# A change to a kernel

A Trainium2 kernel in Tile. Each change is traced through the code before it is run; then its result is given, and at the end why.

## The inputs

From the reference program:

~~~python
kernel_name = 'mk_conv_preact_d4_conv_nhwc128_8b66a7'
~~~

The reference program's inputs, by name, type and shape:

~~~text
x: float32 [4, 128, 128, 128]
L0_conv_w_off: float32 [72, 128]
L0_conv_b_off: float32 [72]
L0_conv_w_def: float32 [128, 128, 3, 3]
L1_conv_W: float32 [9, 128, 128]
L2_conv_Wself: float32 [128, 128]
L2_conv_Wm: float32 [128, 128]
L2_conv_Wk: float32 [128, 128]
L3_conv_norm_g: float32 [128]
L3_conv_norm_b: float32 [128]
L3_conv_left_w: float32 [128, 128]
L3_conv_left_b: float32 [128]
L3_conv_right_w: float32 [128, 128]
L3_conv_right_b: float32 [128]
L3_conv_lgate_w: float32 [128, 128]
L3_conv_lgate_b: float32 [128]
L3_conv_rgate_w: float32 [128, 128]
L3_conv_rgate_b: float32 [128]
L3_conv_ogate_w: float32 [128, 128]
L3_conv_ogate_b: float32 [128]
L3_conv_onorm_g: float32 [128]
L3_conv_onorm_b: float32 [128]
L3_conv_to_out_w: float32 [128, 128]
L3_conv_to_out_b: float32 [128]
~~~

## The kernel

This version passes the check below. Parts that the changes do not touch are left out, as marked.

~~~python
from contextlib import ExitStack
from itertools import chain
import concourse.bass as bass
import concourse.tile as tile
from concourse import mybir
from concourse.masks import make_identity
from concourse._compat import with_exitstack
F32 = mybir.dt.float32
I32 = mybir.dt.int32
BF16 = mybir.dt.bfloat16
AF = mybir.ActivationFunctionType
ALU = mybir.AluOpType
# ... lines 13 to 15 left out
P = 128
B = 4
S = 128
NG = 4
NK = 9
NL = NK * NG
# ... lines 22 to 24 left out
PADW = S + 2
# ... lines 26 to 28 left out
NQ = 4
DQ = P // NQ
WCAT = 4 * P + P
RY, RX = 3, 4
SY, SX = RY + 2, RX + 2
# ... lines 34 to 39 left out
NYB = S // RY + 1
# ... lines 41 to 44 left out
OW = PADW + 2
# ... lines 46 to 92 left out
    nc.vector.tensor_copy(wide[:, 1], d.unsqueeze(2).to_broadcast([P, NGN, GS]))
    col = psum.tile([P, 2], F32, name="gn_ps2", tag="gn_ps")
    for i in range(2):
        nc.tensor.matmul(
            col[:, i : i + 1], lhsT=wide[:, i].rearrange("p g r -> p (g r)"),
            rhs=c.mean[:, 0:1], start=True, stop=True,
        )
    mvp = work.tile([P, 2], F32, name="gf_mvp")
    nc.vector.tensor_copy(mvp, col)
    return scale_shift(nc, c, keep, mvp[:, 0:1], mvp[:, 1:2], tag)
def gn_part(nc, c, work, keep, psum, stats, tag, at="gn_ps"):
    mv = stats
    mean_ps = psum.tile([P, 1], F32, name="gn_ps3", tag=at)
    nc.tensor.matmul(mean_ps, lhsT=c.gmean, rhs=mv[:, 0:1], start=True, stop=True)
    mean = keep.tile([P, 1], F32, name=f"m_{tag}")
    nc.vector.tensor_copy(mean, mean_ps)
    d = work.tile([P, 1], F32, name="gp_d")
    nc.vector.tensor_tensor(d, mv[:, 0:1], mean, ALU.subtract)
    nc.vector.tensor_tensor(d, d, d, ALU.mult)
    nc.vector.tensor_tensor(d, d, mv[:, 1:2], ALU.add)
    var_ps = psum.tile([P, 1], F32, name="gn_ps4", tag=at)
    nc.tensor.matmul(var_ps, lhsT=c.gmean, rhs=d, start=True, stop=True)
    var = work.tile([P, 1], F32, name="gp_var")
    nc.vector.tensor_copy(var, var_ps)
    return (mean, *scale_shift(nc, c, keep, mean, var, tag))
def gn_steps(nc, c, work, keep, psum, stats, tag, got):
    n = stats.shape[2]
    mv = work.tile([P, NGN, 2], F32, name="gf_mv")
    for g in range(NGN):
        nc.vector.bn_aggr(mv[:, g, :], stats[:, g, :, :].rearrange("p n s -> p (n s)", n=n))
        if g % 8 == 7:
            yield
    mean_bc = psum.tile([P, NGN], F32, name="gn_ps", tag="gn_ps")
    mcol = work.tile([P, NGN], F32, name="gf_mcol")
    nc.vector.tensor_copy(mcol, mv[:, :, 0])
    yield
    nc.tensor.matmul(mean_bc, lhsT=c.mean, rhs=mcol, start=True, stop=True)
    yield
    d = work.tile([P, NGN], F32, name="gf_d")
    nc.vector.tensor_tensor(d, mcol, mean_bc, ALU.subtract)
    nc.vector.tensor_tensor(d, d, d, ALU.mult)
    nc.vector.tensor_tensor(d, d, mv[:, :, 1], ALU.add)
    wide = work.tile([P, 2, NGN, GS], F32, name="gf_wide")
    nc.vector.tensor_copy(wide[:, 0], mcol.unsqueeze(2).to_broadcast([P, NGN, GS]))
    nc.vector.tensor_copy(wide[:, 1], d.unsqueeze(2).to_broadcast([P, NGN, GS]))
    yield
    col = psum.tile([P, 2], F32, name="gn_ps2", tag="gn_ps")
    for i in range(2):
        nc.tensor.matmul(
            col[:, i : i + 1], lhsT=wide[:, i].rearrange("p g r -> p (g r)"),
            rhs=c.mean[:, 0:1], start=True, stop=True,
        )
    yield
    mvp = work.tile([P, 2], F32, name="gf_mvp")
    nc.vector.tensor_copy(mvp, col)
    yield
    got.extend(scale_shift(nc, c, keep, mvp[:, 0:1], mvp[:, 1:2], tag))
    yield
def deform_layer(tc, c, small, x, w_off, b_off, w_def, x1, tabs, offs, offys):
    nc = tc.nc
    RC = 16
    RO = 4
    LOAD_STEPS = 3
    with ExitStack() as ctx:
        wp = ctx.enter_context(tc.tile_pool(name="l0w", bufs=1))
        ps_g = ctx.enter_context(tc.tile_pool(name="l0ps_g", bufs=1, space=PSUM))
        ps_t = ctx.enter_context(tc.tile_pool(name="l0ps_t", bufs=1, space=PSUM))
        ps_v = ctx.enter_context(tc.tile_pool(name="l0ps_v", bufs=2, space=PSUM))
        ps_c = ctx.enter_context(tc.tile_pool(name="l0ps_c", bufs=1, space=PSUM))
        NPY, NPX = RY + 1, RX
        NPH = NPY + NPX
        KS = 3
        keep = ctx.enter_context(tc.tile_pool(name="l0keep", bufs=2))
        one = ctx.enter_context(tc.tile_pool(name="l0one", bufs=1))
        two = ctx.enter_context(tc.tile_pool(name="l0two", bufs=2))
        three = ctx.enter_context(tc.tile_pool(name="l0three", bufs=3))
        woff = wp.tile([P, 2 * NL], F32, name="woff")
        boff = wp.tile([2 * NL, 1], F32, name="boff")
        wdef = wp.tile([P, NK, P], F32, name="wdef")
        wsum = wp.tile([2 * NL, 1], F32, name="wsum")
# ... lines 173 to 179 stand in the diff
        pixels = [wp.tile([P, NXB + 1, CG], F32, name=f"pixels_{i}") for i in range(3)]
        parts = wp.tile([2 * NL, NPART, RO * OW], BF16, name="parts")
        def rims():
            zero = two.tile([P, 2 * SX * P], F32, name="zero", tag="x1c")
            nc.vector.memset(zero, 0.0)
            zoff = zero[0 : 2 * NL - NLY, 0 : NPART * OW].bitcast(BF16)
            zoff = zoff.rearrange("p (n l) -> p n l", n=NPART)
            row = (NXB + 1) * CG
            for b in range(B):
                for ch, r0, n in ((0, CH - 2, 2), (S // CH + 1, 0, 1)):
                    for g in range(NG):
                        nc.scalar.dma_start(
                            tabs[b][ch, g, r0 : r0 + n].rearrange("r s x c -> (r s) (x c)"),
                            zero[0 : n * SX, 0:row],
                        )
                for xb, s0, s1 in ((0, 0, 2), (NXB, 2, SX)):
                    for sx in range(s0, s1):
                        nc.scalar.dma_start(
                            tabs[b][1 : S // CH + 1, :, :, sx, xb, :].rearrange(
                                "h g r c -> (h g r) c"
                            ),
                            zero[0:S, 0:P].rearrange("p (i c) -> p i c", c=CG),
                        )
                rows_ = offs[b].rearrange("(p n) l -> p n l", n=NPART)
                nc.scalar.dma_start(rows_[:, :, 0 : 2 * OW], zoff)
                nc.scalar.dma_start(rows_[:, :, (S + 2) * OW :], zoff)
                for r0 in (0, S + 2):
                    nc.scalar.dma_start(
                        offys[b][:, r0 : r0 + 2].rearrange("p r k c -> p (r k c)"),
                        zero[0 : 2 * NG, 0 : 2 * KS * OW],
                    )
        def tables():
            def lanes(t):
                return t.rearrange("p (g s) -> p g s", s=LG)[:, :, 0:NS].rearrange(
                    "p g (y x) -> p g y x", x=SX
                )
            downi = one.tile([1, RY, LANES], I32, name="downi", tag="rows")
            nc.gpsimd.memset(downi, 0)
            for i in range(RY):
                nc.gpsimd.iota(
                    lanes(downi[:, i]), pattern=[[0, NG], [-1, SY], [0, SX]], base=1 + i,
                    channel_multiplier=0,
                )
            down = one.tile([1, RY, LANES], F32, name="down", tag="rest")
            nc.gpsimd.tensor_copy(down, downi)
            awayi = two.tile([NG, NPH, LANES], I32, name="awayi", tag="x1c")
            nc.gpsimd.memset(awayi, 64)
            for i in range(NPY):
                nc.gpsimd.iota(
                    lanes(awayi[:, i]), pattern=[[0, NG], [1, SY], [0, SX]], base=-1 - i,
                    channel_multiplier=0,
                )
            for i in range(NPX):
                nc.gpsimd.iota(
                    lanes(awayi[:, NPY + i]), pattern=[[0, NG], [0, SY], [1, SX]], base=-1 - i,
                    channel_multiplier=0,
                )
            away = two.tile([NG, NPH, LANES], F32, name="away", tag="x1c")
            nc.gpsimd.tensor_copy(away, awayi)
            nc.gpsimd.affine_select(
                out=away, in_=away, pattern=[[0, NPH], [1, LANES]], compare_op=ALU.is_ge,
                fill=64.0, base=0, channel_multiplier=-LG,
            )
            nc.gpsimd.affine_select(
                out=away, in_=away, pattern=[[0, NPH], [-1, LANES]], compare_op=ALU.is_ge,
                fill=64.0, base=NS - 1, channel_multiplier=LG,
            )
            picks = one.tile([NG, 3, 4, 32], F32, name="picks", tag="rows")
            for i, sign in enumerate((1.0, -1.0, -1.0)):
                nc.gpsimd.memset(picks[:, i], sign)
            for i in range(2):
                first = 1 + NSPLIT * i
                nc.gpsimd.affine_select(
                    out=picks[:, i], in_=picks[:, i], pattern=[[0, 4], [1, 32]],
                    compare_op=ALU.is_ge, fill=0.0, base=-first, channel_multiplier=-NPART,
                )
                nc.gpsimd.affine_select(
                    out=picks[:, i], in_=picks[:, i], pattern=[[0, 4], [-1, 32]],
                    compare_op=ALU.is_ge, fill=0.0, base=first + NSPLIT - 1,
                    channel_multiplier=NPART,
                )
            nc.gpsimd.affine_select(
                out=picks[:, 2], in_=picks[:, 2], pattern=[[0, 4], [-1, 32]],
                compare_op=ALU.is_ge, fill=0.0, base=0, channel_multiplier=0,
            )
            for t in (*places, last):
                nc.gpsimd.memset(t, 1.0)
            for t in (wide, parts):
                nc.gpsimd.memset(t, 0.0)
            yield
            lane_ps = ps_g.tile([LANES, RY], F32, name="lane_ps", tag="gn_ps")
            for i in range(RY):
                nc.tensor.matmul(
                    lane_ps[:, i : i + 1], lhsT=down[:, i], rhs=c.ones[0:1, 0:1],
                    start=True, stop=True,
                )
            nc.vector.tensor_copy(lane_y, lane_ps)
            picks16 = one.tile([NG, 3, P], BF16, name="picks16", tag="ve")
            nc.vector.tensor_copy(picks16, picks.rearrange("g k q r -> g k (q r)"))
            kinds = three.tile([NG, 3, NPH * LANES], BF16, name="kinds", tag="v")
            flat = away.rearrange("g i l -> g (i l)")
            nc.vector.tensor_scalar(kinds[:, 2], flat, 0.0, None, ALU.is_equal)
            nc.vector.scalar_tensor_tensor(
                kinds[:, 0], flat, -1.0, kinds[:, 2], ALU.is_equal, ALU.subtract
            )
            nc.vector.scalar_tensor_tensor(
                kinds[:, 1], flat, 1.0, kinds[:, 0], ALU.is_equal, ALU.add
            )
            nc.vector.tensor_tensor(kinds[:, 1], kinds[:, 1], kinds[:, 2], ALU.subtract)
            to = spread.rearrange("p i l -> p (i l)")
            n = NPH * LANES // 2
            tp = ps_t.tile([P, KS + 1, 512], F32, name="t_ps")
            for h in range(2):
                at = slice(h * n, (h + 1) * n)
                for i in range(3):
                    nc.tensor.matmul(
                        tp[:, h, 0:n], lhsT=picks16[:, i], rhs=kinds[:, i, at],
                        start=i == 0, stop=i == 2,
                    )
                nc.scalar.copy(to[:, at], tp[:, h, 0:n])
            wsum_ps = ps_g.tile([2 * NL, 1], F32, name="wsum_ps", tag="gn_ps")
            nc.tensor.matmul(wsum_ps, lhsT=woff, rhs=c.ones[:, 0:1], start=True, stop=True)
            nc.vector.tensor_copy(wsum, wsum_ps)
            yield
        scales = {}
        def counted(b, dense):
            stats = one.tile([P, NGN, S // RC, 6], F32, name="stats0")
            for r in range(S // RC):
                if dense:
                    xc = three.tile([P, RC, S], F32, name="xc", tag="v")
                else:
                    xc = one.tile([P, RC, S], F32, name="xin")
                nc.sync.dma_start(xc, x[b, :, r * RC : (r + 1) * RC, :])
                for _ in range(1 if dense else LOAD_STEPS):
                    yield
                for g in range(NGN):
                    nc.vector.bn_stats(stats[:, g, r, :], xc[:, :, g * GS : (g + 1) * GS])
                    if g % 8 == 7:
                        yield
            if not dense:
                look_ahead(b)
            got = []
            yield from gn_steps(nc, c, one, keep, ps_g, stats, "x", got)
            _, s, t = got
            across = ps_g.tile([2 * NL, 2, P], F32, name="st_ps", tag="gn_ps")
            for i, v in enumerate((s, t)):
                diag = one.tile([P, P], F32, name=f"diag_{i}")
                nc.vector.tensor_scalar(diag, c.ident, v, None, ALU.mult)
                nc.tensor.matmul(
                    across[:, i], lhsT=c.ones[:, 0 : 2 * NL], rhs=diag, start=True, stop=True
                )
            yield
            st = keep.tile([2 * NL, 2, P], F32, name="st")
            nc.vector.tensor_copy(st, across)
            koff = keep.tile([2 * NL, S], F32, name="koff")
            nc.vector.tensor_scalar(koff, st[:, 1], wsum, boff, ALU.mult, ALU.add)
            scales[b] = (s, t, st, koff)
            yield
        def prepared(b, y0):
# ... lines 339 to 345 stand in the diff
                    rows = one.tile([P, NG, CH, CG], F32, name="rows")
                pt = ps_g.tile([P, RO, P], F32, name="img_ps", tag="gn_ps")
                for i in range(RO):
                    nc.tensor.transpose(pt[:, i], xc[:, h + i, :], c.ident)
                yield
                h0 = h % (2 * RO)
                nc.scalar.activation(
                    rows[:, :, h0 : h0 + RO], pt.rearrange("p r (g c) -> p g r c", g=NG),
                    AF.Identity, bias=t, scale=s,
                )
                if h0:
                    ch = (y0 + h) // CH + 1
                    for q in range(RX):
                        src = rows[q:S:RX].rearrange("x g r c -> x (g r) c")
                        for sx, x0 in ((q + 2, 0), (q - 2, 1)):
                            if sx >= 0:
                                nc.sync.dma_start(
                                    table[ch, :, :, sx, x0 : x0 + NXB, :].rearrange(
                                        "g r x c -> x (g r) c"
# ... lines 365 to 370 stand in the diff
                if h + RO == RC:
                    look_ahead(b)
                yield
                off = wide[:, :, 2 : S + 2]
                nc.vector.tensor_tensor(
                    off, po, st[:, 0].unsqueeze(1).to_broadcast([2 * NL, RO, S]), ALU.mult
                )
                nc.gpsimd.tensor_tensor(
                    off, off, koff.unsqueeze(1).to_broadcast([2 * NL, RO, S]), ALU.add
                )
                yield
                n = (b * S + y0 + h) // RO
                def to(i):
                    return parts[:, i].rearrange("p (r c) -> p r c", c=OW)[:, :, 2 : S + 2]
                def high(t, c0):
                    halves = t.rearrange("p r c -> p (r c)").bitcast(BF16)
                    halves = halves.rearrange("p (r c two) -> p r c two", r=RO, two=2)
                    return halves[:, :, c0 : c0 + S, 1]
                rest = one.tile([2 * NL, RO, S], F32, name="rest")
                nc.scalar.copy(to(0), high(wide, 2))
                nc.gpsimd.tensor_tensor(rest, off, high(wide, 2), ALU.subtract)
                r0 = y0 + h + 2
                for kx in range(KS):
                    nc.sync.dma_start(
                        offys[b][:, r0 : r0 + RO, kx, :],
                        wide[2 * NG * kx : 2 * NG * (kx + 1), :, 2 - kx : 2 - kx + OW],
                    )
                nc.vector.tensor_reduce(ranges[:, 0, n : n + 1], off, AX.XY, ALU.max)
                yield
                nc.vector.tensor_reduce(ranges[:, 1, n : n + 1], off, AX.XY, ALU.min)
                nc.scalar.copy(to(1), high(rest, 0))
                nc.gpsimd.tensor_tensor(to(2), rest, high(rest, 0), ALU.subtract)
                yield
                nc.vector.tensor_scalar(
                    parts[:, NSPLIT:], parts[:, 0:NSPLIT], 0.0, None, ALU.max
                )
                nc.sync.dma_start(
                    offs[b].rearrange("(p n) l -> p n l", n=NPART)[:, :, r0 * OW : (r0 + RO) * OW],
                    parts[NLY:],
                )
                ready[b] = y0 + h + RO
                yield
                yield
        WIDE = (S + 4) * OW
        X0 = (2 * NL - NLY - NL) * NPART
        def shifted(b, first, ky, row, count):
            whole = offs[b]
            return bass.AP(
                whole.tensor, whole.offset + first * WIDE + (row - ky + 2) * OW + 2,
                [[WIDE, NG * NPART], [NG * NPART * WIDE - 1, KS], [1, count]],
            )
        def same_on_lanes(b, g, row):
            whole = offys[b]
            return bass.AP(
                whole.tensor,
                whole.offset + (g * (S + 4) + row + 2) * KS * OW,
# ... lines 427 to 433 stand in the diff
                nc.sync.dma_start(
                    y[q * LG : (q + 1) * LG, 0 : KS - 1].rearrange("p i r k c -> p i (r k c)"),
                    same_on_lanes(b, q, RY * j),
                )
                nc.sync.dma_start(
                    t[32 * q + 1 : 32 * q + KROWS].rearrange("p k r c -> p k (r c)"),
                    shifted(b, first, ky, RY * j, RY * OW),
                )
            if j + 1 == NYB:
                for q in (KS - 1, KS):
                    first, ky = from_[q]
                    nc.sync.dma_start(
                        last[32 * q + 1 : 32 * q + KROWS].rearrange("p k r c -> p k (r c)"),
                        shifted(b, first, ky, PADW - 1, OW),
                    )
            return t
        def load_pixels(b, j):
            t = pixels[(b * NYB + j) % 3]
            p = 0
            while p < SY:
                ch, r = divmod(CH - 2 + RY * j + p, CH)
                n = min(SY - p, CH - r)
                for g in range(NG):
                    l0 = g * LG + p * SX
                    nc.sync.dma_start(
                        t[l0 : l0 + n * SX].rearrange("l x c -> l (x c)"),
                        tabs[b][ch, g, r : r + n].rearrange("r s x c -> (r s) (x c)"),
                    )
                p += n
            return t
        def spread_offsets(src, rows, taps):
            tp = ps_t.tile([P, KS + 1, 512], F32, name="t_ps")
            ph0 = 0 if rows == RY else RY
            for i in range(NPX):
                cs = slice(i, OW, RX)
                for q in (*taps, KS):
                    at = slice(32 * q, 32 * q + KROWS)
                    to = tp[0:LANES, q, 0 : rows * OW].rearrange("p (r c) -> p r c", c=OW)
                    if q < KS:
                        nc.tensor.matmul(
                            to[:, :, cs], lhsT=spread[at, NPY + i, :], rhs=src[at, :, cs],
                            start=True, stop=True,
                        )
                    elif i < rows:
                        nc.tensor.matmul(
                            to[:, i], lhsT=spread[at, ph0 + i, :], rhs=src[at, i],
                            start=True, stop=True,
                        )
            return tp
        def across(n, r):
            t = tent[n % 4][:, 0 : KS - 1, r].rearrange("p k x c -> p k (x c)")
            nc.scalar.activation(t, t, AF.Abs, bias=lane_y[:, r : r + 1])
        def lowered(n):
            t = tent[n % 4][:, 0 : KS - 1]
            nc.vector.tensor_scalar(t, t, 1.0, 0.0, ALU.subtract, ALU.min)
        def tents(tp, m, loaded, rows):
            n = rows * OW
            ty = two.tile([LANES, RY * OW], F32, name="ty")
            nc.scalar.copy(ty[:, 0:n], tp[0:LANES, KS, 0:n])
            tx = tp[0:LANES, 0:KS, 0:n].rearrange("p k (r c) -> p k r c", c=OW)
            if loaded is not None:
                nc.vector.tensor_tensor(loaded, loaded, tx[:, 0 : KS - 1], ALU.mult)
            nc.vector.tensor_tensor(
                m, ty[:, 0:n].rearrange("p (r c) -> p r c", c=OW), tx[:, KS - 1], ALU.mult
            )
        def sample(m, pix, i, rows):
            n = rows * RX
            vp = ps_v.tile([P, 4 * n + 2 * rows], F32, name="v_ps")
            for h in range(5 if i + 1 == NG_X else 4):
                xb = 4 * i + h
                w = RX if xb < NXB else 2
                for g in range(NG):
                    at = slice(g * LG, g * LG + NS)
                    nc.tensor.matmul(
                        vp[g * CG : (g + 1) * CG, h * n : h * n + rows * w].rearrange(
                            "p (k c) -> p k c", c=w
                        ),
                        lhsT=pix[at, xb, :], rhs=m[at, :, RX * xb : RX * xb + w],
                        start=True, stop=True,
                    )
# ... lines 514 to 540 left out
                    to_count.extend(
                        (stats[:, g, y // RC - 1, :], chunk[b][:, :, g * GS : (g + 1) * GS])
                        for g in range(NGN)
                    )
                    nc.sync.dma_start(x1[b, :, y - RC : y, :], chunk[b])
        def count(n):
            for _ in range(min(n, len(to_count))):
                nc.vector.bn_stats(*to_count.pop(0))
        def convolved(b, y0, y1, terms, stats, first, each):
            n = y1 - y0
            xr = one.tile([P, RY, S], F32, name="xres")
            nc.sync.dma_start(xr[:, 0:n], x[b, :, y0:y1, :])
            pc = ps_c.tile([P, RY, S], F32, name="conv_ps")
            todo = [(term, kx) for term in terms for kx in range(3)]
            for m, ((ky, at, v, k0, r0, r1), kx) in enumerate(todo):
                if m >= first and (m - first) % each == 0:
                    yield
                nc.tensor.matmul(
                    pc[:, at : at + r1 - r0, :], lhsT=wdef[:, 3 * ky + kx, :],
                    rhs=v[:, k0 // KS, r0:r1, kx, kx : kx + S],
                    start=m == 0, stop=m + 1 == len(todo),
                )
            yield
            finish(b, y0, y1, pc, xr, stats)
        def terms_of(j, before, now):
            if j == 0:
                return 0, 1, [(2, 0, now, 6, 2, 3), (1, 0, now, 3, 1, 2), (0, 0, now, 0, 0, 1)]
            return RY * j - 2, RY * j + 1, [
                (0, 0, before, 0, 1, 3), (1, 0, before, 3, 2, 3),
                (0, 2, now, 0, 0, 1), (2, 0, now, 6, 0, 3), (1, 1, now, 3, 0, 2),
            ]
        blocks = [(b, j) for b in range(B) for j in range(NYB)]
        norms = [None] * B
        ready = [0] * B
        given = [0] * B
        beside = {"now": None, "ahead": None, "norms": [], "count": 1, "row": (0, 0)}
        def x1_norm(b, stats):
            got = []
            yield from gn_steps(nc, c, one, small, ps_g, stats, f"x1_{b}", got)
            norms[b] = got[1:]
        def next_job():
            b, row = beside["row"]
            nb = next((i for i in range(b, B) if given[i] < S), B)
            lead = (nb - b) * S + (given[nb] if nb < B else 0) - row
            if beside["count"] <= min(nb, B - 1) or (lead > 20 and beside["count"] == b + 1 < B):
                beside["count"] += 1
                return counted(beside["count"] - 1, False)
            if nb < B:
                given[nb] += RC
                return prepared(nb, given[nb] - RC)
            return None
        def look_ahead(b):
            job = next_job()
            if job is not None:
                next(job)
            beside["ahead"] = job
        def step(b, row):
            beside["row"] = (b, row)
            if beside["now"] is None:
                if beside["norms"]:
                    beside["now"] = beside["norms"].pop(0)
                else:
                    beside["now"] = beside["ahead"] or next_job()
                    beside["ahead"] = None
                if beside["now"] is None:
                    return False
            try:
                next(beside["now"])
            except StopIteration:
                beside["now"] = None
            return True
        def need(b, row):
            while ready[b] <= min(row, S - 1):
                step(b, row)
        rows_in = {}
        def spread_row(n, kx):
            return spread_offsets(rows_in[n][:, kx], RY, range(KS))
        def multiply(n, kx, tp):
            t = tent[n % 4][:, :, :, kx]
            tents(tp, t[:, KS - 1], t[:, 0 : KS - 1], RY)
# ... lines 621 to 627 stand in the diff
        nc.scalar.dma_start(woff[:, NLY:], w_off[:, NLY:])
        nc.scalar.dma_start(boff[NLY:], b_off[:, NLY:].rearrange("o n -> n o"))
        for kx in range(KS):
            at = slice(2 * NG * kx, 2 * NG * (kx + 1))
            nc.scalar.dma_start(
                woff[:, at].rearrange("p (i g) -> p i g", g=NG),
                w_off[:, 0:NLY].rearrange("p (i k g) -> p i k g", k=KS, g=NG)[:, :, kx],
            )
            nc.scalar.dma_start(
                boff[at],
                b_off[:, 0:NLY].rearrange("o (i k g) -> i k g o", k=KS, g=NG)[:, kx],
            )
        nc.scalar.dma_start(wdef, w_def)
        beside["now"] = next_job()
        building = tables()
        next(building)
        rims()
        for i, _ in enumerate(counted(0, True)):
            if i == 5:
# ... lines 647 to 664 stand in the diff
            end = j + 1 == NYB
            if end:
                me = one.tile([LANES, KS, 1, OW], F32, name="me")
# ... lines 668 to 677 stand in the diff
                    keep_samples(*vps)
                if i % 2 == 0:
# ... lines 680 to 697 stand in the diff
            if j == 0:
                if b:
                    count(len(to_count))
                    beside["norms"].append(x1_norm(b - 1, stats))
                stats = two.tile([P, NGN, S // RC, 6], F32, name="stats1")
            if not end:
                convs = convolved(b, *terms_of(j, before, v), stats, 3, 2)
            else:
                keep_samples(*vps)
                vps = None
                ve = one.tile([P, 1, 1, KS, PADW], F32, name="ve")
                vek = ve.rearrange("p k r x c -> p (k r x) c")
                for i in range(NG_X):
                    keep_samples(sample(me[:, :, 0], pix, i, KS), vek, i, KS)
                convs = chain(
                    convolved(b, *terms_of(j, before, v), stats, 6, 3),
                    convolved(
                        b, S - 1, S,
                        [(2, 0, ve, 0, 0, 1), (1, 0, v, 3, 2, 3), (0, 0, v, 0, 1, 2)], stats, 3, 6,
                    ),
                )
            before = v
        ends = wp.tile([2 * NL, 2], F32, name="ends")
        nc.vector.tensor_reduce(ends[:, 0:1], ranges[:, 0], AX.X, ALU.max)
        nc.vector.tensor_reduce(ends[:, 1:2], ranges[:, 1], AX.X, ALU.min)
        most = wp.tile([2 * NL, 1], F32, name="most")
        nc.vector.scalar_tensor_tensor(most, ends[:, 1:2], -1.0, ends[:, 0:1], ALU.mult, ALU.max)
        for _ in convs:
            pass
        most_ps = ps_g.tile([1, 2 * NL], F32, name="most_ps", tag="gn_ps")
        nc.tensor.matmul(
            most_ps, lhsT=most, rhs=c.ident[0 : 2 * NL, 0 : 2 * NL], start=True, stop=True
        )
        row = wp.tile([1, 1], F32, name="most_row")
        nc.vector.tensor_reduce(row, most_ps, AX.X, ALU.max)
        nc.vector.tensor_scalar(row, row, 1.0, None, ALU.is_gt)
        far = small.tile([1, 1], I32, name="far")
        nc.vector.tensor_copy(far, row)
        count(len(to_count))
        beside["norms"].append(x1_norm(B - 1, stats))
        while step(B, S):
            pass
        return norms, far
def deform_general(tc, c, norms, x, w_off, b_off, w_def, x1, imgs):
    nc = tc.nc
    RC = 16
    RB = 4
    YB = 8
    with ExitStack() as ctx:
        wp = ctx.enter_context(tc.tile_pool(name="l0w", bufs=1))
        keep = ctx.enter_context(tc.tile_pool(name="l0keep", bufs=2))
        one = ctx.enter_context(tc.tile_pool(name="l0one", bufs=1))
        two = ctx.enter_context(tc.tile_pool(name="l0two", bufs=2))
        three = ctx.enter_context(tc.tile_pool(name="l0three", bufs=3))
        ps_g = ctx.enter_context(tc.tile_pool(name="l0ps_g", bufs=1, space=PSUM))
        ps_i = ctx.enter_context(tc.tile_pool(name="l0ps_i", bufs=1, space=PSUM))
        ps_o = ctx.enter_context(tc.tile_pool(name="l0ps_o", bufs=1, space=PSUM))
        ps_t = ctx.enter_context(tc.tile_pool(name="l0ps_t", bufs=3, space=PSUM))
        ps_c = ctx.enter_context(tc.tile_pool(name="l0ps_c", bufs=2, space=PSUM))
        woff = wp.tile([P, 2 * NL], F32, name="woff")
        nc.scalar.dma_start(woff, w_off)
        wdef = wp.tile([P, NK, P], F32, name="wdef")
        nc.scalar.dma_start(wdef, w_def)
        base = wp.tile([P, 2, 3, 3, NG], F32, name="base")
        basei = wp.tile([P, 2, 3, 3, NG], I32, name="basei")
        nc.gpsimd.iota(
            basei[:, 0], pattern=[[1, 3], [0, 3], [0, NG]], base=0, channel_multiplier=0
        )
        nc.gpsimd.iota(
            basei[:, 1], pattern=[[0, 3], [1, 3], [0, NG]], base=0, channel_multiplier=1
        )
        nc.vector.tensor_copy(base, basei)
        base = base.rearrange("p d i j g -> p (d i j g)")
        boff = wp.tile([P, 2 * NL], F32, name="boff")
        nc.scalar.dma_start(boff, b_off.partition_broadcast(P))
        nc.vector.tensor_tensor(base, base, boff, ALU.add)
        rowi = wp.tile([P, S], I32, name="rowi")
        nc.gpsimd.iota(rowi, pattern=[[1, S]], base=0, channel_multiplier=0)
        row = wp.tile([P, S], F32, name="row")
        nc.vector.tensor_copy(row, rowi)
        groupi = wp.tile([P, NK, NG], I32, name="groupi")
# ... lines 779 to 781 left out
        group = wp.tile([P, NK, NG], F32, name="group")
# ... lines 783 to 786 left out
        wsum = wp.tile([P, 2 * NL], F32, name="wsum")
        nc.vector.tensor_copy(wsum, wsum_ps)
        rim = wp.tile([104, 5, 3 * 2 * CG], F32, name="rim")
# ... lines 790 to 794 left out
        def norm_and_table(b):
            stats = one.tile([P, NGN, S // RC, 6], F32, name="stats0")
            for r in range(S // RC):
# ... lines 798 to 801 left out
                yield
            _, s, t = gn_free(nc, c, one, keep, ps_g, stats, "x")
# ... lines 804 to 806 left out
            yield
# ... lines 808 to 817 left out
            for y0 in range(0, S, YB):
# ... lines 819 to 843 left out
                yield
            put(now, S, 2)
            yield
# ... lines 847 to 886 left out
        for _ in norm_and_table(0):
            pass
        for b in range(B):
# ... lines 890 to 943 left out
            for _ in ahead:
# ... lines 945 to 949 left out
def scan_layer(tc, c, small, x1, w, norms, x2T, later):
# ... lines 951 to 959 left out
    with ExitStack() as ctx:
        wp = ctx.enter_context(tc.tile_pool(name="l1w", bufs=1))
# ... lines 962 to 967 left out
        stats = wp.tile([P, 2, B, CH, 6], F32, name="stats2")
        parts_of = wp.tile([P, B, NCH, 2], F32, name="parts2")
        wt = wp.tile([P, TAPS, P], F32, name="wconv")
        nc.scalar.dma_start(wt, w.rearrange("k i o -> i k o"))
        taps = wt.rearrange("i (a r) o -> i r a o", r=PHASES)
        less2 = wp.tile([P, PHASES, P], F32, name="less2")
# ... lines 974 to 977 left out
        ):
            both[name] = wp.tile([P, PHASES, P], F32, name=name)
            nc.vector.tensor_tensor(both[name], one, other, ALU.add)
        both["w012"] = wp.tile([P, PHASES, P], F32, name="w012")
        nc.vector.tensor_tensor(both["w012"], both["w01"], taps[:, 2], ALU.add)
        add, less = ALU.add, ALU.subtract
        carry = [wp.tile([P, 2 * PHASES, B, WP], F32, name=f"carry_{i}") for i in range(2)]
# ... lines 985 to 1019 left out
        def count(n):
            for _ in range(min(n, len(to_count))):
# ... lines 1022 to 1038 left out
        ready = {0: (px, scaled(px))}
        for y in range(S):
# ... lines 1041 to 1045 left out
            px, rt = ready.pop(y)
# ... lines 1047 to 1062 left out
            if y + 1 < S:
                pn = turned(y + 1)
                ready[y + 1] = (pn, scaled(pn))
# ... lines 1066 to 1128 left out
        away = wp.tile([P, B, NCH], F32, name="away2")
# ... lines 1130 to 1137 left out
def weave(*parts):
    done = [0] * len(parts)
    out = []
    for _ in range(sum(map(len, parts))):
# ... lines 1142 to 1148 left out
def last_weights(tc, c, pool, w2, w3):
# ... lines 1150 to 1164 left out
    def load(prep):
# ... lines 1166 to 1171 left out
        blocks = w.raw[:, 0 : WCAT - P].rearrange("p (q n e) -> p q n e", q=NQ, n=4)
        bblocks = w.braw[:, 0 : WCAT - P].rearrange("p (q n e) -> p q n e", q=NQ, n=4)
        both = ((left_w, left_b), (right_w, right_b), (lgate_w, lgate_b), (rgate_w, rgate_b))
        for n, (wgt, bias) in enumerate(both):
            nc.scalar.dma_start(blocks[:, :, n, :], wgt.rearrange("p (q e) -> p q e", q=NQ))
# ... lines 1177 to 1200 left out
def message_and_triangle(tc, c, x2T, x3d, gates, counted, w, out):
# ... lines 1202 to 1212 left out
    with ExitStack() as ctx:
        wp = ctx.enter_context(tc.tile_pool(name="l3w", bufs=1))
# ... lines 1215 to 1217 left out
        one = ctx.enter_context(tc.tile_pool(name="l3one", bufs=1))
# ... lines 1219 to 1224 left out
        ps_g = ctx.enter_context(tc.tile_pool(name="l3ps_g", bufs=2, space=PSUM))
# ... lines 1226 to 1254 left out
        normed = [wp.tile([P, JB, P], F32, name=f"normed_{i}") for i in range(2)]
# ... lines 1256 to 1258 left out
        def prelude(b):
# ... lines 1260 to 1274 left out
            def factors_of_x2():
                var = two.tile([P, 1], F32, name="gp_var")
                nc.vector.tensor_copy(var, v["ps"])
                _, v["s"], v["t"] = scale_shift(nc, c, two, v["mean"], var, "x2")
# ... lines 1279 to 1322 left out
        def sums_of(b):
# ... lines 1324 to 1359 left out
            def means():
                _, _, less, lessb, squares = got[b]
# ... lines 1362 to 1368 left out
            def variances():
                _, _, less, lessb, squares = got[b]
# ... lines 1371 to 1534 left out
        def given(b):
# ... lines 1536 to 1559 left out
            def turn(k):
                gt, _ = pend[k]
# ... lines 1562 to 1639 left out
def tile_preact_convs(ctx: ExitStack, tc: tile.TileContext, x, w_off, b_off, w_def, w_conv,
# ... lines 1641 to 1651 left out
    offs = [
        dram.tile([(2 * NL - NLY) * NPART, (S + 4) * OW], BF16, name=f"off_{b}") for b in range(B)
    ]
    offys = [dram.tile([2 * NG, S + 4, 3, OW], F32, name=f"offy_{b}") for b in range(B)]
# ... lines 1656 to 1702 left out
~~~

## The check

Each version is built for the chip and then run in the instruction-level simulator with its race detector on. The run must end, and the outputs must be finite and agree with the reference within bounds. A version can fail by a data race, a semaphore race, a deadlock, NaN or inf, wrong values, a read of memory that it has not written, or a refusal by the build. The simulator fills memory that was never written with NaN and refuses most reads of bytes that still belong to an earlier tile. Tile gives a tile its slot at its first write; tiles of one tag take their slots in the order in which the code first writes them, while other ready work may be reordered; a deadlock over slots is found when the kernel is built.

## Change 1, to the kernel above

~~~diff
--- before.py
+++ after.py
@@ -173,7 +173,7 @@
         ranges = wp.tile([2 * NL, 2, B * S // RO], F32, name="ranges")
         spread = wp.tile([P, NPH, LANES], BF16, name="spread")
         lane_y = wp.tile([LANES, RY], F32, name="lane_y")
-        places = [wp.tile([P, KS, RY, OW], BF16, name=f"places_{i}") for i in range(2)]
+        places = [wp.tile([P, KS, RY, OW], BF16, name=f"places_{i}") for i in range(3)]
         wide = wp.tile([2 * NL, RO, OW + 2], F32, name="offwide")
         tent = [wp.tile([LANES, KS, RY, KS, OW], F32, name=f"tent_{i}") for i in range(4)]
         last = wp.tile([P, 3, 1, OW], BF16, name="places_last")
@@ -339,7 +339,8 @@
             table = tabs[b]
             xc = one.tile([P, RC, S], F32, name="xin")
             nc.sync.dma_start(xc, x[b, :, y0 : y0 + RC, :])
-            yield
+            for _ in range(3):
+                yield
             s, t, st, koff = scales[b]
             for h in range(0, RC, RO):
                 if h % (2 * RO) == 0:
@@ -365,6 +366,7 @@
                                     ),
                                     src,
                                 )
+                yield
                 yield
                 po = ps_g.tile([2 * NL, RO, S], F32, name="off_ps", tag="gn_ps")
                 nc.tensor.matmul(po, lhsT=woff, rhs=xc[:, h : h + RO, :], start=True, stop=True)
@@ -427,7 +429,7 @@
                 [[0, LG], [(NG * (S + 4) - 1) * KS * OW, KS - 1], [1, RY * KS * OW]],
             )
         def load_places(b, j):
-            t = places[(b * NYB + j) % 2]
+            t = places[(b * NYB + j) % 3]
             y = tent[(b * NYB + j) % 4]
             from_ = [(X0 + KS * NG * NPART * ky, ky) for ky in range(KS)] + [(0, KS - 1)]
             for q, (first, ky) in enumerate(from_):
@@ -621,7 +623,7 @@
         def load_row(n):
             if n < len(blocks):
                 b, j = blocks[n]
-                need(b, RY * j + 2)
+                need(b, RY * j + 3)
                 rows_in[n] = load_places(b, j)
         order = {getattr(mybir.EngineType, e) for e in ("PE", "Activation", "DVE", "Pool", "SP")}
         ctx.enter_context(tc.manual_schedule(engines=order))
@@ -647,18 +649,17 @@
                 next(building)
             if i == 10:
                 next(beside["now"])
-        load_row(0)
-        load_row(1)
-        pixel_tiles = {0: load_pixels(*blocks[0])}
-        for r in range(RY):
-            across(0, r)
-        lowered(0)
+        for n in range(3):
+            load_row(n)
+        pixel_tiles = {n: load_pixels(*blocks[n]) for n in range(2)}
+        for n in range(2):
+            for r in range(RY):
+                across(n, r)
+            lowered(n)
         for kx in range(KS):
             multiply(0, kx, spread_row(0, kx))
         vps, before, convs, stats = None, None, iter(()), None
         for n, (b, j) in enumerate(blocks):
-            if n + 1 < len(blocks):
-                pixel_tiles[n + 1] = load_pixels(*blocks[n + 1])
             pix = pixel_tiles.pop(n)
             m = tent[n % 4].rearrange("p k r x c -> p (k r x) c")
             more = n + 1 < len(blocks)
@@ -668,10 +669,12 @@
             v = three.tile([P, KS, RY, KS, PADW], F32, name="v")
             vk = v.rearrange("p k r x c -> p (k r x) c")
             for i in range(NG_X):
-                if i == 1:
-                    load_row(n + 2)
-                kx = i // 2 - 1
-                batch = more and i in (2, 4, 6)
+                if i == 2:
+                    load_row(n + 3)
+                    if n + 2 < len(blocks):
+                        pixel_tiles[n + 2] = load_pixels(*blocks[n + 2])
+                kx = i // 2
+                batch = more and i in (0, 2, 4)
                 if batch:
                     tp = spread_row(n + 1, kx)
                 if vps is not None:
@@ -680,18 +683,17 @@
                     next(convs, None)
                     next(convs, None)
                 vps = sample(m, pix, i, NK * RY), vk, i, NK * RY
-                if more and i < 2:
-                    for r in range(i, 2 * i + 1):
-                        across(n + 1, r)
-                if more and i == 1:
-                    lowered(n + 1)
                 if batch:
                     multiply(n + 1, kx, tp)
+                if n + 2 < len(blocks) and i > 4:
+                    across(n + 2, i - 5)
+                    if i == 7:
+                        lowered(n + 2)
                 if end and i in (3, 5, 7):
                     kx = (i - 3) // 2
                     tents(spread_offsets(last[:, kx], 1, (KS - 1,)), me[:, kx], None, 1)
                 count(6)
-                for _ in range(2 if ready[b] < min(S, RY * j + 26) else 1):
+                for _ in range(2 if ready[b] < min(S, RY * j + 29) else 1):
                     step(b, RY * j + 2)
             for _ in convs:
                 pass
~~~

### Trace

1. Hunks in order.
 - `places` grows from 2 to 3 tiles (SBUF, pool `wp`).
 - `prepared` yields three times after the `xin` load.
 - `prepared` yields once more before `off_ps`.
 - `load_places` picks its tile modulo 3.
 - `load_row` needs row `RY * j + 3`.
 - The prologue loads rows 0 to 2 and pixels 0 and 1, and runs `across`/`lowered` for 0 and 1. The top-of-block `load_pixels(n + 1)` goes.
 - In the block loop, at `i == 2`, come `load_row(n + 3)` and `load_pixels(n + 2)`; batches move to i = 0, 2, 4.
 - `across(n + 2, i - 5)` runs for i > 4, `lowered(n + 2)` at 7, and the pacing constant becomes 29.

2. Constants. NYB = 128 // 3 + 1 = 43, OW = 132. `sample` uses `xb = 4 * i + h`, with five columns in the last group and width 2 at xb = NXB. PADW = 130 = 32·4 + 2 gives NXB = 32, hence NG_X = 8 and i runs 0 to 7. So `i - 5` is 0, 1, 2, exactly the RY rows, and `lowered` follows the last one.

3. Third `places` tile: initialised? `for t in (*places, last): nc.gpsimd.memset(t, 1.0)` unpacks the whole list, so the rows no DMA fills, such as partition 32q, hold 1.0 in tile 2 as well. That memset is in `tables()` before its first yield, and `next(building)` runs before any `load_row`. Space grows by 3·3·132·2 = 2376 bytes per partition. The printed large tiles come to roughly 200 KB against 208 KiB usable, but constants and outer pools are left out, so no total can be formed.

4. `places` rotation. In block n, `load_row(n + 3)` writes tile n % 3. Its last reader is `spread_row(n, 2)`, issued in block n − 1 at i = 4 (or in the prologue for n = 0). The spread at i = 4 of block n reads tile (n + 1) % 3. First trip: row 3 overwrites tile 0 after the prologue's three `spread_row(0, kx)`. The write waits only on instructions already issued.

5. `tent` rotation. In block n four are live: n sampled, n + 1 multiplied, n + 2 made absolute, n + 3 loaded. Row n + 3 takes slot (n − 1) % 4. Is block n − 1 still read at i == 2? All its `sample` calls were issued in block n − 1; the leftover `keep_samples(*vps)` reads PSUM, not `tent`. Block 0 writes slot 3, which is fresh. No overlap remains.

6. Order within one row. Row 2: loaded in the prologue, `across`/`lowered` in block 0 at i = 5 to 7, multiplied in block 1 at i = 0, 2, 4, sampled in block 2. Row 1: lowered in the prologue, multiplied in block 0. For general n, load in n − 3, abs in n − 2, multiply in n − 1, sample in n. At the tail n = 171, `more` is false and both other guards are false. At n = 170 the multiply uses row 171, lowered in block 169 since 171 < 172. `kx = i // 2` gives 0, 1, 2 at batches; `end` reassigns `kx` only after `multiply`.

7. `pixels` rotation. Block n writes tile (n + 2) % 3 = (n − 1) % 3; its readers, including the `me` samples of an end block, were all issued in block n − 1. `pixel_tiles.pop(n)` finds 0 and 1 from the prologue and later keys from block n − 2.

8. The riskier question: does `load_pixels(n + 2)` read `tabs` rows not yet written in program order? Tracking cannot order a read after a write issued later. The table is written per CH rows, under `if h0`, with h0 in {0, 4}, so CH = 2·RO = 8. `ready[b] = y0 + h + RO` advances by 4, so ready = 8k + 4 means only rows below 8k are in the table.
 Pixels for block row j reach table row CH − 2 + 3j + 4, which is image row 3j + 2. Just before, `load_row` for j + 1 demanded ready > 3(j + 1) + 3 = 3j + 6, so ready ≥ 3j + 7. In the bad phase written rows number at least ready − 4 ≥ 3j + 3, covering 0 to 3j + 2. With the old `+ 2` this bound would miss by one; the `+ 3` closes it.

9. Edges of that bound. Prologue: row 2 needs 9, so ready ≥ 12 and 8 rows are in the table; pixels 1 read up to row 5. At j = 41 the next row asks min(129, 127), so ready = 128. At j = 42 the next row belongs to batch b + 1, but `load_row` of j = 42 itself already forced ready[b] = 128. At j = 0 of a new batch, `load_row` of j = 1 needs 6, giving ready 8. The final block is covered by its own load. Rim chunks come from `rims()`, called earlier.

10. Offsets for the places. `same_on_lanes` reads padded rows 3j + 1 to 3j + 4, image rows 3j - 1 to 3j + 2; ready > 3j + 3 covers them, and `ready` is set after both offset DMAs are issued. `last` is rewritten in the block at j = 39 and read at j = 42 (i = 3, 5, 7); the previous batch's readers are forty blocks back.

11. Added yields: could scratch slots cross? `xin` has one slot. `look_ahead` starts the next job once, after the last matmul on the old `xc` is issued, so the new load waits only backwards. The two added yields issue nothing. `scales[b]` is read once the job becomes `now`; for batch 0 the single `next` at i == 10 stops at the first yield, and `need` resumes it after `counted(0, True)` ends. The `gn_ps` slot: `pt` is consumed by the activation before the new yield; one job runs at a time.

12. Can `need` spin or scales collide in `keep` (bufs 2)? `need(b + 1, …)` may start `counted(b + 2)` when lead > 20, but by then ready[b] = 128, so scales of b have no reader left to issue. `next_job` returns None only when every batch is given, and `ready` still reaches 128 as jobs drain.

13. PSUM `t_ps` (one slot): batches at 0, 2, 4 and end spreads at 3, 5, 7 each issue their `tents` before the next spread, so the slot is freed by earlier instructions. `ty` has two slots. Operands are those of before: no new engine or dtype combination.

14. Weighing. No printed line yields a fault. The riskiest new access is `load_pixels(n + 2)` two blocks early, closed by `need(b, RY * j + 3)` in the `load_row(n + 3)` just above it, with exactly zero rows of slack. What remains is space in unseen pools. The forecast is a pass.

Verdict before the run: it passes the check (chance of passing: 88 in 100).

### Result

The version passed the check. It also gave the right result on a Trainium2 chip.

## Why change 1 passed

A near version produced NaN or inf:

~~~text
NonfiniteError: off_0_86 has 72 nan elements, 0.25252525252525254%
~~~

From that version to this one:

~~~diff
--- before.py
+++ after.py
@@ -624,5 +624,5 @@
             if n < len(blocks):
                 b, j = blocks[n]
-                need(b, RY * j + 2)
+                need(b, RY * j + 3)
                 rows_in[n] = load_places(b, j)
         order = {getattr(mybir.EngineType, e) for e in ("PE", "Activation", "DVE", "Pool", "SP")}
~~~

The deciding rule is in the code: `shifted` must read only offset rows whose write has already been issued. It starts at `(row - ky + 2) * OW + 2`, moves back one element per kx, and reads `RY * OW` = 396 elements. It therefore runs 2, 1 and 0 elements into the next row for kx = 0, 1, 2. For ky = 0 that row is padded row 3j + 5, image row 3j + 3.

The near version's message fits. With 4 × 6 × 3 = 72 runs (NPART = 6 inferred), the read has 72 × 396 = 28512 elements, and 72 NaN is 0.2525…%. The overhang is 24 × (2 + 1 + 0) = 72.

`need(b, RY * j + 2)` lets the load go at `ready` = 3j + 3. Likely this is j = 3: `load_row(2)` stops at 12, four steps follow in block 0, and `need` for row 11 is already met while image row 12 is unwritten. `RY * j + 3` forces `ready` ≥ 3j + 4. At j = 42 the overhang is padded row 131, zeroed by `rims`.

In the earlier kernel row 3 was loaded in block 1, with about 16 steps after `ready` = 12, so pacing likely covered the short bound.

The trace in hindsight. Step 8 chose the deciding line, `need(b, RY * j + 3)`, but credited it only with protecting the pixel table. Step 10 is mislabelled: "Offsets for the places. `same_on_lanes` reads". That call fills `tent`; `shifted` fills `places`, and its two-element overhang into image row 3j + 3 was never tested. Step 14 therefore names `load_pixels(n + 2)` as riskiest, while the near version's message names `off_0`. Step 8's worst-case bound recounts correctly, but at j = 2 the third of the four steps likely already issued the table rows, so no run shows that failure. The other numbers hold. Step 3's space doubt, resting on left-out lines, is settled by the build.

To carry over. When a load is moved earlier than its producer's pacing, compute the last element of each flat access pattern, column shifts and overhang included, and check that the wait covers the row holding it.
